# A change to a kernel

A Trainium2 kernel in raw Bass. Each change is traced through the code before it is run; then its result is given, and at the end why.

## The inputs

From the reference program:

~~~python
kernel_name = 'mk_gnn_preln_d1_gnn_r64_b369c9'
~~~

The reference program's inputs, by name, type and shape:

~~~text
x: float32 [50000, 256]
src: int32 [12500]
dst: int32 [12500]
edge_type_240: int32 [12500]
edge_weight: float32 [12500]
L0_gnn_basis1: float32 [10, 256, 256]
L0_gnn_comp1: float32 [240, 10]
L0_gnn_loop_w1: float32 [256, 256]
L0_gnn_bias1: float32 [256]
L0_gnn_basis2: float32 [10, 256, 256]
L0_gnn_comp2: float32 [240, 10]
L0_gnn_loop_w2: float32 [256, 256]
L0_gnn_bias2: float32 [256]
L0_gnn_ln_g: float32 [256]
L0_gnn_ln_b: float32 [256]
L0_gnn_current_time: float32 []
~~~

## The kernel

This version passes the check below. Parts that the changes do not touch are left out, as marked.

~~~python
from contextlib import ExitStack
import concourse.bass as bass
from concourse import mybir
ALU = mybir.AluOpType
ACT = mybir.ActivationFunctionType
AX = mybir.AxisListType
F32 = mybir.dt.float32
F32R = mybir.dt.float32r
I32 = mybir.dt.int32
RMAX = bass.bass_isa.ReduceOp.max
P = 128
LN_EPS = 1e-5
RATE = 0.1
def rgcn_kernel(nc, x, src, dst, edge_type, edge_time, basis1, comp1, loop_w1, bias1,
                basis2, comp2, loop_w2, bias2, ln_g, ln_b, current_time, out):
    N, D = x.shape
    E = src.shape[0]
    R, B = comp1.shape
    KH = D // P
    ET = -(-E // P)
# ... lines 21 to 27 left out
    W2 = 2 * D
    NBK = B * D // W2
    CH = 2 * (NBK - 1)
    TA = 16
    TE = 4
    XC = 8
    AS = 4
    HD = 8
# ... lines 36 to 45 stand in the diff
    assert (N - (NG - 1) * GR) % TG == 0 and E % ROW_PARTS == 0
    assert FULL == P - 1 and REST > 0
    agg1 = nc.dram_tensor("agg1", (N + P, D), F32, kind="Internal").ap()
# ... lines 49 to 51 left out
    def base(g):
        return N - GR if isinstance(g, int) and g == NG - 1 else g * GR
    def rows(t, g):
        return t[bass.ds(base(g), GR), :].rearrange("(p j) d -> p (j d)", p=P)
# ... lines 56 to 59 left out
    with ExitStack() as ctx:
        def sb(name, shape, dt=F32):
            return ctx.enter_context(nc.sbuf_tensor(name, shape, dt))
        def sem(name):
            return ctx.enter_context(nc.semaphore(name))
        ident = sb("ident", [P, P])
# ... lines 66 to 71 left out
        basis_raw = sb("basis_raw", [P, KH, B * D])
        basis_hi = sb("basis_hi", [P, KH, B * D], F32R)
        basis_lo = sb("basis_lo", [P, KH, B * D], F32R)
        loop_hi = sb("loop_hi", [P, 2, KH, D], F32R)
        loop_lo = sb("loop_lo", [P, 2, KH, D], F32R)
# ... lines 77 to 79 left out
        dst_f = sb("dst_f", [P, ET])
        spare = sb("spare", [P, ET])
        sidx = sb("sidx", [P, ET], I32)
        dst_row = sb("dst_row", [P, P, ET], I32)
# ... lines 84 to 86 left out
        tmax = sb("tmax", [P, 4])
# ... lines 88 to 95 left out
        hiA = sb("hiA", [P, 2, W2], F32R)
        loA = sb("loA", [P, 2, W2], F32R)
        hiB = sb("hiB", [P, 2, W2], F32R)
        loB = sb("loB", [P, 2, W2], F32R)
        same = sb("same", [P, 2, P], F32R)
# ... lines 101 to 107 left out
        loop_raw = xg[:, 4, 0:W2].rearrange("p (k d) -> p k d", k=KH)
        msg = xg[:, 4, W2:2 * W2].rearrange("p (s d) -> p s d", s=2)
# ... lines 110 to 112 left out
        def rows_hi(l, t):
            i = t - (ET - ND) if isinstance(t, int) else -1
            if l == 1 or i < 0 or i >= ND - 2:
                return None
            return [hiA[:, i % 2, D:W2], hiB[:, i % 2, D:W2], loop_hi[:, 1, i % 2, :]][i // 2]
        def rows_lo(l, t):
            i = t - (ET - ND) if isinstance(t, int) else -1
            if l == 1 or i < 0 or i >= ND - 2:
                return None
            return [loA[:, i % 2, D:W2], loB[:, i % 2, D:W2], loop_lo[:, 1, i % 2, :]][i // 2]
# ... lines 123 to 128 left out
        def late(l, t):
            return l == 0 and isinstance(t, int) and ET - ND <= t < ET
        def pre_bank(t):
            return psM[1] if late(0, t) and t % 2 == 1 else psT[1]
        def late_pre(t):
            i = t - (ET - ND)
            return xg[:, 2 + i // 4, i % 4 * D:(i % 4 + 1) * D]
        magg20 = basis_raw[:, :, :].rearrange("p k n -> p (k n)").rearrange("p (s d) -> p s d", s=MR)
# ... lines 137 to 143 left out
        a1 = basis_raw[:, :, :].rearrange("p k n -> p (k n)")[:, 0:AS * TG * D].rearrange("p (s w) -> p s w", s=AS)
        spot = dst_row[:, :, :].rearrange("q p t -> q (p t)").bitcast(F32)
        def carve(at, n, w):
            return spot[:, at * W2:at * W2 + n * w].rearrange("p (s w) -> p s w", w=w)
        a2 = carve(0, AS, 2 * W2)
        h0, v, y_odd, yg = carve(2 * AS, HD, W2), carve(2 * AS + HD, 4, W2), carve(2 * AS + HD + 4, 2, W2), \
            carve(2 * AS + HD + 6, 2, W2)
# ... lines 151 to 156 stand in the diff
        psH, psK = [psM[0], psM[1]], [psM[2], psM[3]]
        y_even = psM[4]
        cmv = psS[:, 0:4].rearrange("p (r c) -> p r c", c=2)
# ... lines 160 to 168 left out
        s_dst_row = sem("s_dst_row")
        s_clear = sem("s_clear")
        s_const = sem("s_const")
# ... lines 172 to 174 left out
        s_basis_raw = [sem(f"s_basis_raw{b}") for b in range(NBK)]
# ... lines 176 to 178 left out
        s_td = sem("s_td")
        s_tmax = sem("s_tmax")
        s_exp = sem("s_exp")
        s_list = sem("s_list")
# ... lines 183 to 189 left out
        names = ["tr", "hi", "lo", "mm", "cw", "init", "comb", "msg", "mhi", "mlo", "same", "smm", "magg", "scat", "st"]
        names1 = ["stat", "mv", "std", "rstd", "nmr", "z", "wm", "pre", "dup", "dupc", "sidx"]
        e = [{n: sem(f"e{l}_{n}") for n in names + (names1 if l == 0 else [])} for l in range(2)]
# ... lines 193 to 223 left out
        def after(eng, s, count):
            if not isinstance(count, int) or count > 0:
                eng.wait_ge(s, count)
        def ran(i, n):
            return not isinstance(i, int) or 0 <= i < n
        def looped(eng, first, trips, late, body):
            for it in range(first, 1):
                body(it)
            with eng.Fori(1, trips - late) as it:
                body(it)
            for it in range(trips - late, trips):
                body(it)
        def node_loop(eng, body):
            looped(eng, -1, NQ // TA + 2, 3, body)
        def x_slot(k):
            return (k // 2 + 2) % XC
        def half(k):
            return slice(k % 2 * W2, (k % 2 + 1) * W2)
        def after_yg(eng, it, k):
            if k % 2 == 0:
                after(eng, c_yge, TA // 2 * it + k // 2 + 1)
            else:
                after(eng, c_ygo, TA // 2 * it + (k + 1) // 2)
# ... lines 247 to 252 stand in the diff
                for lo, hi in ((0, 112), (112, FULL)):
                    sp.dma_start(t[lo:hi, :], v[lo * ET:hi * ET].rearrange("(p t) -> p t", t=ET)).then_inc(done, 16)
                sp.dma_start(t[FULL:P, 0:REST], flat(v[FULL * ET:E])).then_inc(done, 16)
            def load_weights(l, loop_w):
                sp.dma_start(loop_raw, loop_w.rearrange("(k p) n -> p k n", p=P)).then_inc(s_w[l], 16)
            def load_bias(l, bias):
                for j in range(TG):
                    sp.dma_start(agg_init[:, j, :], flat(bias).to_broadcast([P, D])).then_inc(s_bias[l], 16)
            def load_dst_row(part):
                a = bass.ds(part * (E // ROW_PARTS), E // ROW_PARTS)
                sp.dma_start(dst_row[:, :, :].rearrange("q p t -> q (p t)")[:, a],
                             flat(dst)[:, a].to_broadcast([P, E // ROW_PARTS])).then_inc(s_dst_row, 16)
# ... lines 265 to 271 left out
            def load_stat_x(l, k):
                if k >= 2:
                    sp.wait_ge(e[l]["st"], 2 * (k - 2) + 2)
                elif l == 1:
                    sp.wait_ge(e[0]["st"], ET)
                sp.dma_start(xg[:, k % 2], rows(x, HG * l + k)).then_inc(e[l]["x"][k % 2], 16)
            sp.wait_ge(s_clear, 5)
# ... lines 279 to 289 stand in the diff
            load_bias(0, bias1)
            load_stat_x(0, 1)
            done1 = 0
            done2 = 0
            sp.wait_ge(s_bias[0], 16 * TG)
            for t in range(ET):
                sp.wait_ge(e[0]["hi"], t + 1)
                for _ in range(5):
# ... lines 298 to 300 left out
                if t == 2:
                    for j in range(2):
                        sp.dma_start(g_bc[:, j, :], flat(ln_g).to_broadcast([P, D])).then_inc(s_gb, 16)
                        sp.dma_start(b_bc[:, j, :], flat(ln_b).to_broadcast([P, D])).then_inc(s_gb, 16)
# ... lines 305 to 311 left out
                if t > MR + 3:
                    for _ in range(2):
# ... lines 314 to 316 left out
                if t == HELD + 2 * TE:
                    sp.wait_ge(s_basis_hi[0], NBK)
                    sp.wait_ge(s_basis_lo[0], NBK)
                    sp.wait_ge(e[0]["scat"], 16 * HELD)
                    for kh in range(KH):
                        sp.dma_start(basis_raw[:, kh], basis2[:, kh * P:(kh + 1) * P, :].rearrange("b p n -> p b n")
# ... lines 323 to 325 left out
                if 0 < t <= ET - ND:
# ... lines 327 to 329 left out
            for i in range(TE):
                sp.wait_ge(e[0]["pe"][i], 16 * len(range(i, ET - ND, TE)))
# ... lines 332 to 345 left out
            for t in range(ET - ND, ET):
                sp.wait_ge(e[0]["pre"], t + 1)
                sp.dma_start(tile_rows(t), late_pre(t)).then_inc(s_late, 16)
            for t in range(ET):
# ... lines 350 to 352 left out
                if t + TE == ET - 20:
                    sp.wait_ge(s_late, 16 * ND)
                if t + TE < ET:
                    load_pre(t + TE)
                if t == ET - 20:
                    sp.wait_ge(s_basis_lo[1], NBK)
# ... lines 359 to 373 left out
            sp.wait_ge(e[1]["same"], ET)
# ... lines 375 to 377 left out
            def store(g, s):
                if isinstance(g, int) and g == NG - 1:
# ... lines 380 to 385 left out
            def nodes_c(it):
                for k in range(XC):
                    g = XC * it + k
                    if ran(g, NG) and not (isinstance(g, int) and g < AS):
# ... lines 390 to 393 left out
                    if ran(g - 6, NG):
                        store(g - 6, (k + 4) % XC)
                    if ran(g + 1, NG) and not (isinstance(g, int) and g + 1 < XC):
                        s = (k + 3) % XC
                        sp.wait_ge(c_out[s], 16 * (it + (k + 1) // XC))
# ... lines 399 to 403 left out
        def _(pool):
            pool.memset(src_i[:], 0).then_inc(s_clear, 1)
            pool.memset(etime[:], 3.0e38).then_inc(s_clear, 1)
            pool.memset(type_i[:], 0).then_inc(s_clear, 1)
            pool.memset(dst_i[:], N + P - 1).then_inc(s_clear, 1)
            pool.memset(dst_row[:, FULL, :], N + P - 1).then_inc(s_clear, 1)
# ... lines 410 to 415 stand in the diff
                               pattern=[[-1, P]], channel_multiplier=1).then_inc(s_const, 1)
            pool.affine_select(out=tril[:], in_=tril[:], compare_op=ALU.is_gt, fill=0.0, base=0,
                               pattern=[[-1, P]], channel_multiplier=1).then_inc(s_const, 1)
            def gather_rows(l, t):
                if l == 0:
                    if t >= TE:
                        pool.wait_ge(e[0]["tr"], t - TE + 1)
                    pool.indirect_dma_start(out=xe[:, t % TE], out_offset=None, in_=x[:, :],
                                            in_offset=bass.IndirectOffsetOnAxis(ap=src_i[:, t:t + 1], axis=0)
                                            ).then_inc(e[0]["row"][t % TE], 16)
                else:
                    pool.wait_ge(e[1]["pe"][t % TE], 16 * (t // TE + 1))
                    pool.indirect_dma_start(out=pe_t[:, t % TE], out_offset=None, in_=agg1[:, :],
                                            in_offset=bass.IndirectOffsetOnAxis(ap=src_i[:, t:t + 1], axis=0),
                                            compute_op=ALU.add).then_inc(e[1]["row"][t % TE], 16)
            def gather_coefs(t):
                if t >= TE:
                    pool.wait_ge(e[0]["cw"], t - TE + 1)
                pool.indirect_dma_start(out=cr[:, t], out_offset=None, in_=comp_d[:, :],
                                        in_offset=bass.IndirectOffsetOnAxis(ap=type_i[:, t:t + 1], axis=0)
                                        ).then_inc(e[0]["coef"][t % TE], 16)
            def scatter(l, t):
# ... lines 438 to 446 left out
                pool.indirect_dma_start(out=(agg1 if l == 0 else agg2)[:, :],
                                        out_offset=bass.IndirectOffsetOnAxis(ap=sidx[:, t:t + 1], axis=0),
                                        in_=magg(l, t), in_offset=None, compute_op=ALU.add
                                        ).then_inc(el["scat"], 16)
            pool.iota(spare[:], pattern=[[0, ET]], base=N, channel_multiplier=1,
                      allow_small_or_imprecise_dtypes=True).then_inc(s_fill, 1)
# ... lines 453 to 460 stand in the diff
                gather_coefs(t)
            pool.wait_ge(s_fill, 1)
# ... lines 463 to 465 left out
            for t in range(ET + 1):
                if t >= LAG and t % 2 == 0 and done + 1 < t:
# ... lines 468 to 472 left out
                if t >= LAG:
# ... lines 474 to 485 left out
            def nodes_c(it):
                for k in range(TA):
                    q = TA * it + k
                    if ran(q - 2, NQ):
                        j = k - 2
                        if isinstance(q, int) and q == 2:
# ... lines 492 to 494 left out
                        pool.tensor_tensor(xs, xs, b_bc[:, :, :].rearrange("p j d -> p (j d)"), ALU.add
                                           ).then_inc(c_xb, 1)
                    if ran(q - 5, NQ - 2):
                        j = k - 5
                        after_yg(pool, it, j)
                        pool.wait_ge(c_xb, q - 4)
                        xs = xg[:, x_slot(j), half(j)]
                        pool.tensor_tensor(xs, yg[:, j % 2], xs, ALU.add).then_inc(c_o, 1)
                    if k % 2 == 1 and ran(q - 4, NQ - 2):
                        after(pool, c_o, q - 5)
                        pool.wait_ge(c_y, q - 3)
                        pool.tensor_tensor(yg[:, k % 2], y_odd[:, (k - 4) // 2 % 2],
                                           g_bc[:, :, :].rearrange("p j d -> p (j d)"), ALU.mult).then_inc(c_ygo, 1)
# ... lines 508 to 514 stand in the diff
                    pe.wait_ge(el["z"], t + 1)
                    tile = xe[:, s]
                else:
                    pe.wait_ge(el["row"][s], 16 * (turn + 1))
                    tile = pe_t[:, s]
                after(pe, el["lo"], t)
                for i in range(KH):
                    last = pe.matmul(psT[0][:, i * P:(i + 1) * P], tile[:, i * P:(i + 1) * P], ident[:],
                                     start=(i == 0), stop=True, is_transpose=True, skip_group_check=True)
                last.then_inc(el["tr"], 1)
# ... lines 525 to 530 stand in the diff
                    pe.matmul(psS[:, 0:D], same[:, s], hiB[:, s, 0:D], start=True, stop=False)
                    pe.wait_ge(el["mlo"], t + 1)
                    pe.matmul(psS[:, 0:D], same[:, s], loB[:, s, 0:D], start=False, stop=True).then_inc(el["smm"], 1)
                def loop_product(t, s):
                    if isinstance(t, int) and t == 0:
                        pe.wait_ge(s_loop_hi, 1)
                        pe.wait_ge(s_loop_lo, 1)
                    after(pe, el["pre"], t - 1 if late(0, t) and t > ET - ND else t)
                    o = pre_bank(t)[:, 0:D]
                    if late(0, t):
                        pe.wait_ge(e[0]["comb"], CH * (ET - 1) + 2)
                    hi, lo = hi_rows(0, t, s), lo_rows(0, t, s)
                    n = 0
                    for kh in range(KH):
                        for h, w in ((hi, loop_hi), (hi, loop_lo), (lo, loop_hi)):
                            last = pe.matmul(o, h[:, kh * P:(kh + 1) * P], w[:, 0, kh, :],
                                             start=(n == 0), stop=(n == 3 * KH - 1))
                            n += 1
# ... lines 549 to 559 stand in the diff
                                if b == 0:
                                    pe.wait_ge(el["hi"], t + 1)
                                    pe.wait_ge(el["lo"], t + 1)
                                    after(pe, el["init"], 2 * t)
                                else:
                                    if l == 1 and b == 1 and isinstance(t, int) and t == 0:
# ... lines 566 to 569 left out
                                for kh in range(KH):
                                    for h, w in ((hi, basis_hi), (hi, basis_lo), (lo, basis_hi)):
                                        last = pe.matmul(psM[b][:], h[:, kh * P:(kh + 1) * P],
                                                         w[:, kh, b * W2:(b + 1) * W2],
# ... lines 574 to 590 stand in the diff
                        loop_product(ET - ND + i, i % 2)
            def nodes_c(it):
                for k in range(TA):
                    q = TA * it + k
                    if ran(q + 2, NQ):
# ... lines 596 to 598 left out
                        if isinstance(q, int) and q == -2:
                            pe.wait_ge(e[1]["lo"], ET)
                        for kh in range(KH):
                            for j in range(2):
                                c = (kh * 2 + j) * P
                                last = pe.matmul(psT[k % 2][:, c:c + P],
                                                 h0[:, (k + 2) % HD, j * D + kh * P:j * D + (kh + 1) * P], ident[:],
                                                 start=(c == 0), stop=True, is_transpose=True, skip_group_check=True)
                        last.then_inc(c_tr, 1)
                    if isinstance(q, int) and q == -1:
                        combine_duplicates(ET - 1, (ET - 1) % 2)
                    if ran(q + 1, NQ):
                        if isinstance(q, int) and q < 2:
# ... lines 612 to 618 left out
                        for nh in range(KH):
                            o = psH[s][:, nh * 2 * P:(nh + 1) * 2 * P]
                            for kh in range(KH):
                                c = kh * 2 * P
                                for w, h in ((loop_hi, hiA), (loop_hi, loA), (loop_lo, hiA)):
                                    pe.matmul(o, w[:, 0, kh, nh * P:(nh + 1) * P], h[:, s, c:c + 2 * P],
                                              start=(nh == 0 and kh == 0 and w is loop_hi and h is hiA), stop=False,
                                              skip_group_check=True)
                        if (k + 1) % 2 == 0:
                            pe.wait_ge(c_a1[(k + 1) // 2 % AS], 16 * (TA // 8 * it + (k + 1) // 8 + 1))
                        a = a1[:, (k + 1) // 2 % AS, half(k + 1)]
                        for nh in range(KH):
                            for j in range(2):
                                c = (nh * 2 + j) * P
                                last = pe.matmul(psH[s][:, c:c + P], a[:, j * D + nh * P:j * D + (nh + 1) * P], ident[:],
                                                 start=False, stop=True, is_transpose=True, skip_group_check=True)
                        last.then_inc(c_m1, 1)
                    if ran(q, NQ):
                        if isinstance(q, int) and q == 0:
# ... lines 638 to 643 left out
                        for j in range(2):
                            o = psK[s][:, j * D:(j + 1) * D]
                            for nh in range(KH):
                                c = (nh * 2 + j) * P
                                for h, w in ((hiB, loop_hi), (hiB, loop_lo), (loB, loop_hi)):
                                    last = pe.matmul(o, h[:, s, c:c + P], w[:, 1, nh, :],
                                                     start=(j == 0 and nh == 0 and h is hiB and w is loop_hi),
                                                     stop=(j == 1 and nh == KH - 1 and h is loB), skip_group_check=True)
                        last.then_inc(c_m2, 1)
# ... lines 653 to 665 stand in the diff
            def split_loop(l):
                act.wait_ge(s_w[l], 16)
                act.activation(loop_hi[:, l], loop_raw, ACT.Copy).then_inc(s_loop_hi, 1)
# ... lines 669 to 676 left out
            def h0_c(it, j, q):
                if j % 2 == 0:
                    act.wait_ge(c_x[x_slot(j)], 16 * (it + j // TA + 1))
                if isinstance(q, int) and q == 0:
                    act.wait_ge(e[1]["same"], ET)
                    act.wait_ge(n_nmr[0], 1)
                if isinstance(q, int) and q == TA:
                    act.wait_ge(n_nmr[1], 1)
                after(act, c_v, q - 7)
                for r in range(2):
                    o = r * D
                    c = bass.ds(2 * q + r, 1)
                    last = act.activation(h0[:, j % HD, o:o + D], xg[:, x_slot(j), half(j)][:, o:o + D], ACT.Relu,
                                          bias=nmr[:, c], scale=rstd[:, c])
                last.then_inc(c_h0, 1)
            for l in range(2):
                el = e[l]
                def start_e(t):
# ... lines 695 to 698 left out
                    elif l == 1:
                        act.wait_ge(e[0]["msg"], ET)
                    act.wait_ge(el["mm"], NBK * t + 1)
# ... lines 702 to 704 left out
                def keep_pre(t):
                    act.wait_ge(e[0]["wm"], t + 1)
                    if late(0, t):
                        act.activation(late_pre(t), pre_bank(t)[:, 0:D], ACT.Copy
                                       ).then_inc(e[0]["pre"], 1)
                    else:
                        if t >= TE:
                            act.wait_ge(e[0]["pe"][t % TE], 16 * (t // TE))
                        act.activation(pe_t[:, t % TE], psT[1][:, 0:D], ACT.Copy).then_inc(e[0]["pre"], 1)
                def hi_msg(t):
                    act.wait_ge(el["msg"], t + 1)
                    after(act, el["smm"], t - 1)
                    act.activation(hiB[:, t % 2, 0:D], msg[:, t % 2], ACT.Copy).then_inc(el["mhi"], 1)
                def hi_e(t):
                    act.wait_ge(el["tr"], t + 1)
                    after(act, el["mm"], NBK * (t - 1))
                    if l == 0:
                        after(act, el["wm"], min(t - 1, ET - ND))
                    act.activation(hi_rows(l, t, t % 2), psT[0][:, 0:D], ACT.Relu).then_inc(el["hi"], 1)
                def magg_e(t):
# ... lines 725 to 727 left out
                    elif t < TE:
# ... lines 729 to 731 left out
                    if l == 0 and t == 0:
                        act.wait_ge(s_basis_lo[0], NBK)
                    act.activation(magg(l, t), psS[:, 0:D], ACT.Copy).then_inc(el["magg"], 1)
                if l == 0:
                    for b in range(2):
                        act.wait_ge(s_basis_raw[b], 32)
# ... lines 738 to 753 stand in the diff
                    act.wait_ge(s_basis2_raw, 16 * KH)
                    act.wait_ge(e[0]["mm"], NBK * ET)
                    for b in range(NBK):
                        split_basis(1, b)
                        if LATE_HEAD + b < ND:
                            keep_pre(ET - ND + LATE_HEAD + b)
                    for i in range(LATE_HEAD + NBK, ND):
                        keep_pre(ET - ND + i)
                    act.wait_ge(n_sum[0], 4)
                    act.activation(rstd[:, 0:HC], rstd[:, 0:HC], ACT.Sqrt, bias=eps[:], scale=0.25).then_inc(n_std[0], 1)
# ... lines 764 to 789 stand in the diff
                        magg_e(t - 1)
                    if l == 0 and t + 2 < ET:
                        norm_e(t + 2)
# ... lines 793 to 795 left out
            act.wait_ge(e[1]["mm"], NBK * ET)
# ... lines 797 to 800 left out
            def nodes_c(it):
                for k in range(TA):
                    q = TA * it + k
                    if ran(q + 2, NQ):
                        act.wait_ge(c_tr, q + 3)
                        after(act, c_m1, q + 1)
                        act.activation(hiA[:, k % 2], psT[k % 2][:], ACT.Relu).then_inc(c_hi, 1)
                    if isinstance(q, int) and q == -2:
                        hi_msg(ET - 1)
                    if isinstance(q, int) and q == -1:
                        magg_e(ET - 1)
                    drain = isinstance(q, int) and q >= NQ
                    if ran(q - 2, NQ) and not drain:
                        std_c(q, k)
                    if isinstance(q, int) and q == 2:
# ... lines 816 to 818 left out
                    if ran(q + 3, NQ) and not (isinstance(q, int) and q + 3 < 2):
                        h0_c(it, k + 3, q + 3)
                    if ran(q + 1, NQ):
# ... lines 822 to 824 left out
                    if ran(q - 3, NQ):
                        s = (k - 3) % 2
                        act.wait_ge(c_nmr, q - 2)
                        if k % 2 == 1:
                            after_yg(act, it, k - 5)
                            y = y_even[:]
                        else:
                            after_yg(act, it, k - 7)
                            y = y_odd[:, (k - 3) // 2 % 2]
                        for j in range(2):
                            last = act.activation(y[:, j * D:(j + 1) * D], v[:, (k - 3) % 4, j * D:(j + 1) * D],
                                                  ACT.Identity, bias=cnr[:, s, 1, j:j + 1], scale=cnr[:, s, 0, j:j + 1])
                        last.then_inc(c_y, 1)
                    if drain and ran(q - 2, NQ):
# ... lines 839 to 841 left out
        def _(dve):
            def split_basis(l, b):
                c = slice(b * W2, (b + 1) * W2)
                dve.wait_ge(s_basis_hi[l], b + 1)
                dve.tensor_tensor(basis_lo[:, :, c], basis_raw[:, :, c], basis_hi[:, :, c].bitcast(F32), ALU.subtract
                                  ).then_inc(s_basis_lo[l], 1)
# ... lines 848 to 854 left out
            def age_edges():
                dve.wait_ge(s_time, 16 * 4)
                dve.tensor_scalar(decay[:], etime[:], -1.0, ctime[:], ALU.mult, ALU.add).then_inc(s_td, 1)
                dve.wait_ge(s_td, 1)
# ... lines 859 to 870 stand in the diff
                dve.tensor_copy(dst_f[:], dst_i[:]).then_inc(s_list, 1)
                dve.wait_ge(s_list, 1)
                dve.wait_ge(s_fill, 2)
                dve.tensor_tensor(spare[:], spare[:], dst_f[:], ALU.subtract).then_inc(s_list, 1)
            def aggregate_nodes(i):
# ... lines 876 to 878 left out
                dve.tensor_tensor(rstd[:, c], st[:, c, 2], st[:, c, 5], ALU.add).then_inc(n_sum[i], 1)
# ... lines 880 to 882 left out
                dve.scalar_tensor_tensor(out=rstd[:, c], in0=rstd[:, c], scalar=1.0 / 64, in1=sdif[:],
                                         op0=ALU.mult, op1=ALU.add).then_inc(n_sum[i], 1)
                dve.tensor_tensor(nmr[:, c], st[:, c, 1], st[:, c, 4], ALU.add).then_inc(n_sum[i], 1)
# ... lines 886 to 909 left out
            for l in range(2):
                el = e[l]
                def lo_e(t, s):
                    dve.wait_ge(el["hi"], t + 1)
                    split_lo(lo_rows(l, t, s), psT[0], hi_rows(l, t, s), D, el["lo"])
                def lo_messages(t, s):
                    dve.wait_ge(el["mhi"], t + 1)
                    after(dve, el["smm"], t - 1)
                    dve.tensor_tensor(loB[:, s, 0:D], msg[:, s], hiB[:, s, 0:D].bitcast(F32), ALU.subtract
                                      ).then_inc(el["mlo"], 1)
                def weigh(t, s, slot, turn):
# ... lines 921 to 924 left out
                    dve.tensor_scalar(cw[:, s], cr[:, bass.ds(t, 1), l * B:(l + 1) * B].rearrange("p a b -> p (a b)"),
                                      decay[:, bass.ds(t, 1)], None, ALU.mult).then_inc(el["cw"], 1)
                def combine(t, s, b):
                    if b == 1:
                        dve.wait_ge(el["cw"], t + 1)
                    dve.wait_ge(el["mm"], NBK * t + b + 1)
                    for j in range(2):
# ... lines 932 to 935 left out
                            dve.wait_ge(el["comb"], CH * t + n - 1)
                        dve.scalar_tensor_tensor(out=acc[:, s, j], in0=psM[b][:, j * D:(j + 1) * D],
                                                 scalar=cw[:, s, n + 2:n + 3], in1=acc[:, s, j],
# ... lines 939 to 945 stand in the diff
                    after(dve, el["dupc"], t)
                    dve.tensor_tensor_reduce(out=junk[:], in0=same[:, s].bitcast(F32), in1=tril[:], scale=1.0, scalar=0.0,
                                             op0=ALU.mult, op1=ALU.add, accum_out=dup[:, 0:1]).then_inc(el["dup"], 1)
                def detour_e(t):
                    dve.wait_ge(el["dup"], t + 1)
                    after(dve, el["sidx"], t)
                    dve.tensor_scalar(dup[:, 1:2], dup[:, 0:1], 1.0, spare[:, bass.ds(t, 1)], ALU.min, ALU.mult
                                      ).then_inc(el["dupc"], 1)
                def index_e(t):
                    dve.wait_ge(el["dupc"], t + 1)
                    dve.tensor_tensor(sidx[:, bass.ds(t, 1)], dup[:, 1:2], dst_f[:, bass.ds(t, 1)], ALU.add
                                      ).then_inc(el["sidx"], 1)
                def measure_x(t, it, k):
                    if k % 2 == 0:
                        dve.wait_ge(el["x"][k // 2], 16 * (it + 1))
                        dve.sem_inc(s_dve_go, 1)
                    for j in range(2):
                        last = dve.bn_stats(st[:, bass.ds(2 * t + j + l * HC, 1), :].rearrange("p a b -> p (a b)"),
# ... lines 964 to 988 stand in the diff
                    dve.wait_ge(e[0]["init"], 2 * ET)
                    weigh(0, 0, 0, 0)
                    aggregate_nodes(0)
                    for b in range(NBK):
                        split_basis(1, b)
                    finish_nodes(0)
                    lo_e(0, 0)
                    dve.wait_ge(e[0]["smm"], ET)
                def edges(it):
                    for k in range(TE):
                        t = TE * it + k
                        s = k % 2
                        here, before, next1 = ran(t, ET), ran(t - 1, ET), ran(t + 1, ET)
                        next2 = l == 0 and ran(t + 2, ET)
                        final = isinstance(t, int) and t in (ET - 1, ET)
# ... lines 1004 to 1023 stand in the diff
                            count_e(t - 1, 1 - s)
                        if here:
                            combine(t, s, 2)
                        if final and t == ET - 1:
                            same_e(t, s)
# ... lines 1029 to 1034 left out
                        if before and not final and l == 0:
                            detour_e(t - 1)
                        if next1:
                            lo_e(t + 1, 1 - s)
                        if before and not final and l == 0:
# ... lines 1040 to 1044 left out
                        if next1:
                            weigh(t + 1, 1 - s, (k + 1) % TE, it + (k + 1) // TE)
                        if next2:
                            nmr_e(t + 2)
                        if here:
                            measure_x(t, it, k)
                            combine(t, s, 4)
# ... lines 1052 to 1057 stand in the diff
                dve.wait_ge(c_hi2, q + 2)
                split_lo(loB[:, s], psH[s], hiB[:, s], W2, c_lo2)
            def close_c(q):
# ... lines 1061 to 1070 left out
                dve.tensor_tensor(xs, yg[:, q % 2], xs, ALU.add).then_inc(c_oz, 1)
            def nodes_c(it):
                for k in range(TA):
                    q = TA * it + k
                    if isinstance(q, int) and q == 0:
                        aggregate_nodes(1)
                    if isinstance(q, int) and q == 3:
                        finish_nodes(1)
                    if ran(q - 1, NQ):
                        j = k - 1
                        if j % 2 == 0:
                            dve.wait_ge(c_a2[j // 2 % AS], 16 * (TA // 8 * it + j // 8 + 1))
                        dve.wait_ge(c_m2, q)
                        dve.tensor_tensor(psK[j % 2][:], psK[j % 2][:], a2[:, j // 2 % AS, half(j)], ALU.add
                                          ).then_inc(c_t2, 1)
                    if ran(q + 2, NQ):
                        dve.wait_ge(c_hi, q + 3)
                        split_lo(loA[:, k % 2], psT[k % 2], hiA[:, k % 2], W2, c_lo)
                    if ran(q - 1, NQ):
# ... lines 1090 to 1092 left out
                        dve.scalar_tensor_tensor(out=v[:, j % 4], in0=psK[j % 2][:], scalar=0.0, in1=h0[:, j % HD],
                                                 op0=ALU.max, op1=ALU.add).then_inc(c_v, 1)
                    if q == NQ - 2:
                        lo2_c(q, (k + 1) % 2)
                    if k % 2 == 0 and ran(q - 4, NQ):
                        after(dve, c_o, q - 5)
                        dve.wait_ge(c_y, q - 3)
                        if isinstance(q, int) and q == 4:
# ... lines 1101 to 1105 left out
                    if ran(q - 2, NQ):
# ... lines 1107 to 1110 left out
                    if ran(q - 2, NQ):
# ... lines 1112 to 1114 left out
                    if ran(q - 1, NQ):
                        dve.wait_ge(c_v, q)
                        after(dve, c_mv, q - 1)
                        for r in range(2):
                            last = dve.bn_stats(cst[:, r], v[:, j % 4, r * D:(r + 1) * D])
                        last.then_inc(c_st, 1)
                    if ran(q + 1, NQ) and q != NQ - 2:
                        lo2_c(q, (k + 1) % 2)
                    if ran(q - 1, NQ):
# ... lines 1124 to 1126 left out
                        for r in range(2):
                            last = dve.bn_aggr(cmv[:, r], cst[:, r])
                        last.then_inc(c_mv, 1)
# ... lines 1130 to 1152 left out
~~~

## The check

Each version is built for the chip and then run in the instruction-level simulator with its race detector on. The run must end, and the outputs must be finite and agree with the reference within bounds. A version can fail by a data race, a semaphore race, a deadlock, NaN or inf, wrong values, a read of memory that it has not written, or a refusal by the build. The simulator fills memory that was never written with NaN and refuses most reads of bytes that still belong to an earlier tile. The race detector takes semaphore waits and drains, with what follows from them, as order. Queue order serves between TensorE's matmuls and transposes, except in the row-tile case below; on another engine it does not order a compute instruction's write after an earlier compute instruction's read, whatever the distance. It also counts as data races, when nothing orders them, two engines on one PSUM bank and 32-partition quadrant, reads included; two matmuls from different row tiles of one tiling mode into one bank and quadrant; and two Pool instructions in which different Q7 cores both read or both write the same 16 partitions, the cores being counted from each operand's start partition. A wait on an engine's compute instruction covers its earlier compute instructions. Most reads of SBUF or PSUM bytes last written under another tensor's name are refused, padding included.

## Change 1, to the kernel above

~~~diff
--- before.py
+++ after.py
@@ -36,10 +36,12 @@
     HG = NG // 2
     HC = HG * TG
     MR = 20
-    LAG = 20
+    LAG = 22
     HELD = 3 * (MR + TE)
     ROW_PARTS = 10
+    WARM = 11, 4, 3
     ND = 8
+    WARM_TURN = 24
     LATE_HEAD = 3
     assert KH == 2 and W2 == 512 and B == 2 * NBK and NBK == 5
     assert NG % 2 == 0 and ET % 2 == 0 and HG * 2 == ET and MR % TE == 0 and ET > HELD + 3 * TE
@@ -151,6 +153,10 @@
         cst = sb("cst", [P, 2, 6])
         cstd = sb("cstd", [P, 2, 2])
         cnr = sb("cnr", [P, 2, 2, 2])
+        ones = sb("ones", [1, P])
+        third = sb("third", [P, P])
+        s_turn = sem("s_turn")
+        s_third = sem("s_third")
         psT = [ctx.enter_context(nc.psum_tensor(f"psT{i}", [P, W2], F32)) for i in range(2)]
         psM = [ctx.enter_context(nc.psum_tensor(f"psM{i}", [P, W2], F32)) for i in range(NBK)]
         psS = ctx.enter_context(nc.psum_tensor("psS", [P, W2], F32))
@@ -247,6 +253,11 @@
         block = ctx.enter_context(nc.Block())
         def flat(v):
             return v.rearrange("(a n) -> a n", a=1)
+        def load_basis1(eng, b):
+            for kh in range(KH):
+                eng.dma_start(basis_raw[:, kh, b * W2:(b + 1) * W2],
+                              basis1[b * 2:b * 2 + 2, kh * P:(kh + 1) * P, :].rearrange("b p n -> p b n")
+                              ).then_inc(s_basis_raw[b], 16)
         @block.sync
         def _(sp):
             def load_list(t, v, done):
@@ -279,11 +290,14 @@
             load_list(src_i, src, s_src)
             load_list(etime, edge_time, s_time)
             sp.dma_start(ctime[:, :], flat(current_time).to_broadcast([P, 1])).then_inc(s_time, 16)
+            load_basis1(sp, 2)
             load_list(type_i, edge_type, s_type)
             for l, comp in ((0, comp1), (1, comp2)):
                 sp.dma_start(comp_d[:, l * B:(l + 1) * B], comp).then_inc(s_comp, 16)
+            load_basis1(sp, 3)
             load_weights(0, loop_w1)
             load_list(dst_i, dst, s_dst)
+            load_basis1(sp, 4)
             load_stat_x(0, 0)
             for part in range(ROW_PARTS):
                 load_dst_row(part)
@@ -410,6 +424,7 @@
             pool.memset(ident[:], 0.0).then_inc(s_pool, 1)
             pool.memset(tril[:], 1.0).then_inc(s_pool, 1)
             pool.memset(eps[:], LN_EPS).then_inc(s_const, 1)
+            pool.memset(ones[:], 1.0).then_inc(s_const, 1)
             pool.memset(zero_row[:], 0.0).then_inc(s_fill, 1)
             pool.wait_ge(s_pool, 2)
             pool.affine_select(out=ident[:], in_=ident[:], compare_op=ALU.not_equal, fill=1.0, base=0,
@@ -453,8 +468,6 @@
             pool.wait_ge(s_src, 16 * 3)
             for t in range(3):
                 gather_rows(0, t)
-            pool.wait_ge(s_td, 3)
-            pool.partition_all_reduce(tmax[:, 1:2], tmax[:, 0:1], P, RMAX).then_inc(s_tmax, 1)
             pool.wait_ge(s_type, 16 * 3)
             pool.wait_ge(s_comp, 32)
             for t in range(3):
@@ -508,7 +521,24 @@
             node_loop(pool, nodes_c)
         @block.tensor
         def _(pe):
-            pe.wait_ge(s_const, 3)
+            def keep_warm(n):
+                for _ in range(n):
+                    pe.matmul(psT[1][:, 0:P], ident[:], ident[:], start=True, stop=True, skip_group_check=True)
+            pe.wait_ge(s_const, 4)
+            keep_warm(WARM[0])
+            pe.wait_ge(s_td, 3)
+            pe.matmul(psS[0:1, 0:P], tmax[:, 0:1], ident[:], start=True, stop=True, is_transpose=True).then_inc(s_tmax, 1)
+            keep_warm(WARM[1])
+            def spread_age():
+                pe.wait_ge(s_td, 4)
+                pe.matmul(psS[:, P:P + 1], ones[:], tmax[0:1, 1:2], start=True, stop=True, skip_group_check=True
+                          ).then_inc(s_tmax, 1)
+            def turn_targets():
+                pe.wait_ge(s_list, 1)
+                pe.wait_ge(s_td, 5)
+                for t in range(3):
+                    pe.matmul(psS[:, t * P:(t + 1) * P], dst_f[:, t:t + 1].to_broadcast([P, P]), ident[:],
+                              start=True, stop=True, is_transpose=True, skip_group_check=True).then_inc(s_turn, 1)
             def transpose_edges(l, t, s, turn):
                 el = e[l]
                 if l == 0:
@@ -525,6 +555,9 @@
             for l in range(2):
                 el = e[l]
                 def combine_duplicates(t, s):
+                    if l == 0 and isinstance(t, int) and t == 0:
+                        pe.wait_ge(el["same"], 2)
+                        pe.wait_ge(s_third, 1)
                     pe.wait_ge(el["same"], t + 1)
                     pe.wait_ge(el["mhi"], t + 1)
                     after(pe, el["magg"], t)
@@ -549,11 +582,19 @@
                     last.then_inc(el["wm"], 1)
                 if l == 1:
                     pe.wait_ge(e[0]["magg"], ET)
+                    for _ in range(WARM_TURN):
+                        pe.matmul(psS[:, 0:P], ident[:], ident[:], start=True, stop=True, skip_group_check=True)
                 def edges(it):
                     for k in range(TE):
                         t = TE * it + k
                         for b in range(NBK):
                             if ran(t, ET):
+                                if l == 0 and isinstance(t, int) and t == 0:
+                                    if b == 0:
+                                        keep_warm(WARM[2])
+                                        spread_age()
+                                    if b == 4:
+                                        turn_targets()
                                 if isinstance(t, int) and t == 0:
                                     pe.wait_ge(s_basis_hi[l], b + 1)
                                     pe.wait_ge(s_basis_lo[l], b + 1)
@@ -574,17 +615,16 @@
                                                          start=(n == 0), stop=(n == 3 * KH - 1))
                                         n += 1
                                 last.then_inc(el["mm"], 1)
-                            if l == 0 and b == 0 and ran(t, ET) and not late(l, t):
-                                loop_product(t, k % 2)
-                            if b == 1 and ran(t + 1, ET):
-                                transpose_edges(l, t + 1, (k + 1) % TE, it + (k + 1) // TE)
-                            last_tile = isinstance(t, int) and t == ET - 1
-                            if l == 0 and b == 3 and isinstance(t, int) and t == ET:
-                                for i in range(LATE_HEAD):
-                                    loop_product(ET - ND + i, i % 2)
-                            if b == (1 if last_tile else 3) and ran(t - 1, ET):
-                                if not (l == 1 and isinstance(t, int) and t == ET):
+                            if b == 2:
+                                if l == 0 and ran(t, ET) and not late(l, t):
+                                    loop_product(t, k % 2)
+                                if l == 0 and isinstance(t, int) and t == ET:
+                                    for i in range(LATE_HEAD):
+                                        loop_product(ET - ND + i, i % 2)
+                                if ran(t - 1, ET) and not (l == 1 and isinstance(t, int) and t == ET):
                                     combine_duplicates(t - 1, (k - 1) % 2)
+                                if ran(t + 1, ET):
+                                    transpose_edges(l, t + 1, (k + 1) % TE, it + (k + 1) // TE)
                 looped(pe, -1, ET // TE + 1, 3 if l == 0 else 2, edges)
                 if l == 0:
                     for i in range(LATE_HEAD, ND):
@@ -653,13 +693,10 @@
             node_loop(pe, nodes_c)
         @block.scalar
         def _(act):
-            for b in range(NBK):
-                for kh in range(KH):
-                    act.dma_start(basis_raw[:, kh, b * W2:(b + 1) * W2],
-                                  basis1[b * 2:b * 2 + 2, kh * P:(kh + 1) * P, :].rearrange("b p n -> p b n")
-                                  ).then_inc(s_basis_raw[b], 16)
+            for b in range(2):
+                load_basis1(act, b)
             act.preload_act_table(ACT.Sqrt)
-            act.wait_ge(s_const, 3)
+            act.wait_ge(s_const, 4)
             def split_basis(l, b):
                 c = slice(b * W2, (b + 1) * W2)
                 act.activation(basis_hi[:, :, c], basis_raw[:, :, c], ACT.Copy).then_inc(s_basis_hi[l], 1)
@@ -738,16 +775,17 @@
                         split_basis(0, b)
                     std_e(0)
                     norm_e(0)
+                    hi_e(0)
+                    act.wait_ge(s_basis_raw[2], 32)
+                    split_basis(0, 2)
                     split_loop(0)
                     std_e(1)
-                    act.wait_ge(s_basis_raw[2], 32)
-                    split_basis(0, 2)
+                    act.wait_ge(s_basis_raw[3], 32)
+                    split_basis(0, 3)
                     norm_e(1)
-                    hi_e(0)
-                    for b in range(3, NBK):
-                        act.wait_ge(s_basis_raw[b], 32)
-                        split_basis(0, b)
-                    act.wait_ge(s_td, 6)
+                    act.wait_ge(s_basis_raw[4], 32)
+                    split_basis(0, 4)
+                    act.wait_ge(s_td, 7)
                     act.activation(decay[:], etime[:], ACT.Exp, scale=-RATE).then_inc(s_exp, 1)
                     act.preload_act_table(ACT.Sqrt)
                 else:
@@ -764,26 +802,24 @@
                     act.wait_ge(e[0]["smm"], ET)
                     hi_e(0)
                 for t in range(ET + 1):
-                    if t == ET - 1:
-                        hi_msg(t - 1)
                     if t < ET:
                         start_e(t)
+                    if l == 0 and t == ET:
+                        for i in range(2):
+                            keep_pre(ET - ND + i)
+                    if t > 0 and not (l == 1 and t == ET):
+                        hi_msg(t - 1)
                     if t == ET - 1 and l == 1:
                         magg_e(t - 1)
                         for q in range(2):
                             h0_c(0, q, q)
-                    if l == 0 and t == ET:
-                        for i in range(2):
-                            keep_pre(ET - ND + i)
-                    if t > 0 and t != ET - 1 and not (l == 1 and t == ET):
-                        hi_msg(t - 1)
+                    if t + 1 < ET:
+                        hi_e(t + 1)
                     if l == 0 and t < ET and not late(0, t):
                         keep_pre(t)
                     if l == 0 and t == ET:
                         for i in range(2, LATE_HEAD):
                             keep_pre(ET - ND + i)
-                    if t + 1 < ET:
-                        hi_e(t + 1)
                     if l == 0 and t + 2 < ET:
                         std_e(t + 2)
                     if t > 0 and not (l == 1 and t >= ET - 1):
@@ -859,12 +895,15 @@
                 dve.tensor_scalar(decay[:], decay[:], 0.0, None, ALU.max).then_inc(s_td, 1)
                 dve.wait_ge(s_td, 2)
                 dve.tensor_reduce(tmax[:, 0:1], decay[:], AX.X, ALU.max).then_inc(s_td, 1)
+            def largest_age():
+                dve.wait_ge(s_tmax, 1)
+                dve.tensor_reduce(tmax[0:1, 1:2], psS[0:1, 0:P], AX.X, ALU.max).then_inc(s_td, 1)
             def scale_ages():
-                dve.wait_ge(s_tmax, 1)
-                dve.tensor_scalar(tmax[:, 2:3], tmax[:, 1:2], 1e-8, None, ALU.add).then_inc(s_td, 1)
-                dve.wait_ge(s_td, 4)
+                dve.wait_ge(s_tmax, 2)
+                dve.tensor_scalar(tmax[:, 2:3], psS[:, P:P + 1], 1e-8, None, ALU.add).then_inc(s_td, 1)
+                dve.wait_ge(s_td, 5)
                 dve.reciprocal(tmax[:, 3:4], tmax[:, 2:3]).then_inc(s_td, 1)
-                dve.wait_ge(s_td, 5)
+                dve.wait_ge(s_td, 6)
                 dve.tensor_scalar(etime[:], decay[:], tmax[:, 3:4], None, ALU.mult).then_inc(s_td, 1)
             def list_edges():
                 dve.wait_ge(s_dst, 16 * 3)
@@ -939,7 +978,15 @@
                                                  op0=ALU.mult, op1=ALU.add).then_inc(el["comb"], 1)
                 def same_e(t, s):
                     after(dve, el["smm"], t - 1)
-                    dve.tensor_scalar(same[:, s], dst_row[:, :, bass.ds(t, 1)].rearrange("q p t -> q (p t)"),
+                    if l == 0 and isinstance(t, int) and t < 2:
+                        dve.wait_ge(s_turn, t + 1)
+                        targets = psS[:, t * P:(t + 1) * P]
+                    elif l == 0 and isinstance(t, int) and t == 2:
+                        dve.wait_ge(s_third, 1)
+                        targets = third[:]
+                    else:
+                        targets = dst_row[:, :, bass.ds(t, 1)].rearrange("q p t -> q (p t)")
+                    dve.tensor_scalar(same[:, s], targets,
                                       dst_f[:, bass.ds(t, 1)], None, ALU.is_equal).then_inc(el["same"], 1)
                 def count_e(t, s):
                     dve.wait_ge(el["same"], t + 1)
@@ -964,25 +1011,30 @@
                                             xg[:, k // 2, (2 * (k % 2) + j) * D:(2 * (k % 2) + j + 1) * D])
                     last.then_inc(el["st"], 1)
                 if l == 0:
+                    split_basis(0, 0)
                     age_edges()
                     measure_e(0, 0, 0)
                     aggregate_e(0)
-                    split_basis(0, 0)
                     rstd_e(0)
                     nmr_e(0)
+                    split_basis(0, 1)
+                    largest_age()
+                    lo_e(0, 0)
+                    scale_ages()
                     measure_e(1, 1, 0)
                     aggregate_e(1)
+                    split_basis(0, 2)
                     split_loop(0)
-                    split_basis(0, 1)
                     rstd_e(1)
                     nmr_e(1)
-                    scale_ages()
-                    split_basis(0, 2)
-                    lo_e(0, 0)
                     split_basis(0, 3)
-                    split_basis(0, 4)
                     list_edges()
                     dve.wait_ge(s_list, 2)
+                    split_basis(0, 4)
+                    for t in range(2):
+                        same_e(t, t)
+                    dve.wait_ge(s_turn, 3)
+                    dve.tensor_copy(third[:], psS[:, 2 * P:3 * P]).then_inc(s_third, 1)
                     dve.wait_ge(s_exp, 1)
                     weigh(0, 0, 0, 0)
                 else:
@@ -1004,20 +1056,16 @@
                         if l == 1 and isinstance(t, int) and t == 3:
                             split_loop(1)
                         if before:
-                            if l == 0 and isinstance(t, int) and t == 1:
-                                dve.wait_ge(s_dst_row, 16 * ROW_PARTS)
-                            if not (final and t == ET):
+                            if not (final and t == ET) and not (l == 0 and isinstance(t, int) and t in (1, 2)):
                                 same_e(t - 1, 1 - s)
-                        if final:
+                        if before:
                             lo_messages(t - 1, 1 - s)
-                            if t == ET - 1 and l == 0:
+                            if final and t == ET - 1 and l == 0:
                                 count_e(t - 1, 1 - s)
                                 detour_e(t - 1)
                                 index_e(t - 1)
                         if here:
                             combine(t, s, 1)
-                        if before and not final:
-                            lo_messages(t - 1, 1 - s)
                         if next2:
                             measure_e(t + 2, (k + 2) % TE, it + (k + 2) // TE)
                         if before and not final and l == 0:
@@ -1052,6 +1100,8 @@
                             dve.wait_ge(el["comb"], CH * (t + 1))
                             after(dve, el["mlo"], t - 1)
                             dve.tensor_tensor(msg[:, s], acc[:, s, 0], acc[:, s, 1], ALU.add).then_inc(el["msg"], 1)
+                        if l == 0 and isinstance(t, int) and t == 3:
+                            dve.wait_ge(s_dst_row, 16 * ROW_PARTS)
                 looped(dve, 0, ET // TE + 1, 3 if l == 0 else 2, edges)
             dve.wait_ge(e[1]["mm"], NBK * ET)
             def lo2_c(q, s):
~~~

### Trace

1. Hunks in order.
 - Constants: `LAG` 20 to 22, plus `WARM`, `WARM_TURN`.
 - New `ones` [1,P], `third` [P,P], `s_turn`, `s_third`.
 - `load_basis1`: chunks 2 to 4 go to the sync queue, chunks 0 and 1 stay on ACT.
 - Pool: `ones` memset counts on `s_const`; `partition_all_reduce` removed.
 - PE: `keep_warm` into `psT[1]`; transpose of `tmax` into `psS`; `spread_age` and `turn_targets` into `psS`.
 - `combine_duplicates(0)` waits `same` 2 and `s_third` 1; warm matmuls into `psS` at l=1; loop product, duplicates and next transpose all sit at b==2.
 - ACT: prologue reordered, `s_td` 7; `hi_msg` and `hi_e` moved forward.
 - DVE: `largest_age`, `scale_ages` from `psS`; `same_e` reads `psS` or `third` for t<3; prologue reordered; `lo_messages` earlier; the `s_dst_row` wait moves to the end of t==3.

2. `s_const` rises by one: PE and ACT both wait 4 in place of 3. `ones` is written by Pool and read by PE after `s_const` 4. This closes.

3. `s_td` by hand. `age_edges` gives 1, 2, 3. `largest_age` gives 4. `scale_ages` gives 5, 6, 7. PE waits 3 before the transpose of `tmax[:, 0:1]`, 4 before `spread_age` and 5 before `turn_targets`. ACT waits 7 before `Exp`. All counts agree.

4. `s_tmax`: the transpose gives 1, `spread_age` gives 2. `largest_age` waits 1 and reads `psS[0:1, 0:P]`. PE's next write to `psS` is `spread_age`, behind `s_td` 4, which that read raises. `scale_ages` waits 2 and reads `psS[:, P:P + 1]`. PE's next `psS` write is `turn_targets`, behind `s_td` 5, raised by that read. Between them PE writes only `psT[1]`, another bank, and `psM`. No collision so far.

5. Operand legality. `ones[:]` is K=1, M=128 and `tmax[0:1, 1:2]` is K=1, N=1, so the output is [128,1]. The first transpose has M=1, N=128. Three transposes of 128 fp32 fill 384 columns, 1536 bytes, inside one 2 KiB bank. `dst_f[:, t:t + 1].to_broadcast([P, P])` has its partitions in dim 0 and step 0 along the row. Element [p,q] of the transpose is then dst of edge q, as `dst_row` gave. The values are right.

6. Can the prologue deadlock? PE at t=-1, b==2 transposes tile 0 after `z` 1, which ACT gives in `norm_e(0)`. ACT `hi_e(0)` needs `tr` 1. DVE `lo_e(0, 0)` needs `hi` 1 and stands after `largest_age`, whose transposition PE issues before any loop work. At t=0, b=0 PE runs `spread_age` before it waits for the split basis, so DVE's `scale_ages` is freed. At b==2 PE needs `loop_lo`, then `z` 2; DVE does `split_basis(0, 2)`, `split_loop(0)`, `rstd_e(1)`, `nmr_e(1)` without a further PE wait. At b==4 `turn_targets` waits `s_list` 1, given in `list_edges`, ahead of DVE's first `s_turn` wait. No cycle shows.

7. `turn_targets` against `same_e`: is the bank free of PE when DVE reads? PE issues
 `pe.matmul(psS[:, t * P:(t + 1) * P], ... ).then_inc(s_turn, 1)` for t=0, 1, 2 with no wait between the three. DVE runs `for t in range(2): same_e(t, t)` with `dve.wait_ge(s_turn, t + 1)` and `targets = psS[:, t * P:(t + 1) * P]`.
 For t=0 DVE proceeds at `s_turn` 1. Transposes 1 and 2, into columns 128 to 383 of the same bank on all four quadrants, may still be running. For t=1 DVE proceeds at 2, with transpose 2 possibly in flight.

8. Does another wait order those transposes before the reads? DVE's preceding waits are `s_dst`, `s_fill`, `s_list` and, in `split_basis(0, 4)`, `s_basis_hi[0]` 5 from ACT. ACT's `split_basis(0, 4)` stands after `norm_e(1)` and a load; ACT's only visible PE dependence there is `tr` 1, far earlier than `turn_targets`. A wait on transpose 0 covers PE's earlier instructions, not later ones. In the other direction PE waits `s_list` 1 and `s_td` 5, both before the reads, so nothing makes the later transposes wait for them. The two accesses are unordered both ways. The columns are disjoint, but the Trainium skill's PSUM page says a different address in the same bank and quadrant still collides, and its rule is to guard by bank and quadrant. Probable timing, with `split_basis(0, 4)` giving PE a head start, is not an order.

9. The third copy waits `s_turn` 3, so it is clear of the transposes. `combine_duplicates(0)` waits `same` 2 and `s_third` 1, so the first `psS` overwrite follows all three reads.

10. `same_e` afterwards: t=1 and t=2 skip it, tiles 0 and 1 being done. At t=3 tile 2 goes to slot 0 after `smm` 1 and reads `third`. At the end of t=3 DVE waits `s_dst_row` 160; tile 3 at t=4 is the first reader of `dst_row`. Closed.

11. Steady order, t=8: PE at b==2 does `loop_product(8)` (needs `pre` 8), duplicates of 7 (needs `mhi` and `mlo` 8), then transpose 9. ACT does `hi_msg(7)`, `hi_e(9)`, `keep_pre(8)`; DVE does `lo_messages(7)` before `combine(8, .., 1)`. These meet. At t=ET PE's late product i=2 needs `pre` ET-ND+1, given by ACT's two `keep_pre` calls, which precede `hi_msg(ET-1)`. Also met.

12. `LAG` 22: the bodies of the scatter loop and of `magg_e`'s slot wait are left out, so its interplay with `MR` = 20 cannot be settled from what is printed.

13. Ranking. The prologue counts close and no deadlock shows. The fault met first is DVE's read of `psS` in `same_e(0)`, and again in `same_e(1)`, beside PE's remaining transposes into the same bank, with no semaphore in either direction. The missing order holds on every schedule. The forecast is a data race on the PSUM bank.

Verdict before the run: it fails with a data race (chance of passing: 17 in 100).

### Result

The version failed with a data race.

~~~text
PsumBankConflict: PSUM bank conflict (core 0): DVE READ(psS) and the earlier PE WRITE(psS) both use PSUM bank 7, partitions 0-31, and nothing orders them: the earlier instruction is PE instruction #57 and engine DVE is only synchronized with PE instructions through #55.
Prior Instruction I-4213 :  PE Matmult out=[dt.float32@psS_set+256:[[512, 128], [1, 128]]] in=[dt.float32@ident_set:[[128, 128], [1, 128]], dt.float32@dst_f_set+2:[[98, 128], [0, 128]]] start_tensor_calc=True stop_tensor_calc=True is_transpose=True tile_size=(128, 128) tile_position=(0, 0)  update:S[s_turn]++1
Current Instruction I-13108 : DVE TensorScalarPtr wait:S[s_turn]>=1 out=[dt.float32r@same_set:[[256, 128], [1, 128]]] in=[dt.float32@psS_set:[[512, 128], [1, 128]], dt.float32@dst_f_set:[[98, 128], [1, 1]]] op0=AluOpType.is_equal reverse0=False op1=AluOpType.bypass reverse1=False apply_transpose=False is_tensor_scalar_addr=False is_scalar_tensor_tensor=False is_tensor_tensor_scan=False negate_second_output=False  update:S[e0_same]++1
~~~

## Trying a fix

Steps 7 and 8 found it: the `TensorScalarPtr` waiting `s_turn` >= 1 is `same_e(0, 0)`, and PE #57, at `psS`+256, is the third transpose, while DVE is synchronized only through #55. Both early `same_e` reads need `s_turn` 3; the copy into `third` already has it.

~~~diff
--- before.py
+++ after.py
@@ -980,5 +980,5 @@
                     after(dve, el["smm"], t - 1)
                     if l == 0 and isinstance(t, int) and t < 2:
-                        dve.wait_ge(s_turn, t + 1)
+                        dve.wait_ge(s_turn, 3)
                         targets = psS[:, t * P:(t + 1) * P]
                     elif l == 0 and isinstance(t, int) and t == 2:
~~~

All three transposes now precede both reads, and `combine_duplicates(0)` still waits for `same` 2 and `s_third` 1 before PE writes `psS` again. The wait adds no cycle: PE issues the three transposes behind `s_list` 1 and `s_td` 5, both raised earlier on DVE, with no wait between them. What remains is a fault hidden behind this one, chiefly `LAG` 22 against `MR` 20 in left-out scatter code, or the reordered loop. A pass is more likely than not. Chance of passing: 77 in 100.

The patched version passed the check.

The run confirms the repair in the simulator, though the patched version was not run on a chip. The single new wait cures the fault: both early reads now follow all three transposes. It gives up the overlap of those reads with the later transposes, which is the hazard itself, and leaves the copy's own wait for 3 redundant. The pass bears out the forecast, and neither risk it named appeared. No other printed place needs mending.

## Why change 1 failed

The deciding rule is that two engines on one bank and 32-partition quadrant need an order whatever the columns. It stands in the check, the message and the Trainium skill's PSUM page.

Before the change `same_e` took its targets only from `dst_row` in SBUF, so it read no bank that PE could be writing.

On a chip an overlap would be harmful: the skill gives `PSUM_COLLISION` and mostly wrong data for the reader. Whether these would overlap in time is not run.

The trace in hindsight. The trace's forecast was right, by the real cause: step 7 found the pair and step 8 ruled out other orders.

Step 1 is false in "`hi_msg` and `hi_e` moved forward": only `hi_e` did. In a middle trip `hi_msg` still comes directly after `start_e`, and at t = `ET - 1` it moved from before `start_e` to after it. Nothing in the verdict rests on this. Step 4 is false in "PE writes only `psT[1]`, another bank, and `psM`": `transpose_edges` also writes `psT[0]` there, which is another bank than `psS` too, so the step's conclusion stands.

Step 12 left `LAG` 22 open, its loop bodies being left out; the patched version keeps it and passes the check, as it does the orders accepted in steps 4, 6, 9, 10 and 11. The trace named no second kind of fault; the gap in `same_e(1)` is closed by the same edit.

To carry over. When several matmuls fill disjoint columns of one PSUM bank and each raises the semaphore, check that every access by another engine to that bank and quadrant is ordered against each of them: it waits for the matmul, or the matmul waits for it. The hazard goes by bank and quadrant and not by column.
